# A change to a kernel

A Trainium2 kernel in Tile for eight cores. Each change is traced through the code before it is run; then its result is given, and at the end why.

## The inputs

From the reference program:

~~~python
kernel_name = 'mk_macaron_d1_jaxref_r4_8f3172'
~~~

The reference program's inputs, by name, type and shape, before any split over the cores:

~~~text
L0_attn_x: bfloat16 [2, 1024, 512]
L0_attn_w_qkv: bfloat16 [1536, 512]
L0_attn_w_out: bfloat16 [512, 512]
L0_attn_b_out: bfloat16 [512]
L0_ffn_gate_up_proj: bfloat16 [8, 704, 512]
L0_ffn_down_proj: bfloat16 [8, 512, 352]
L0_ffn_router_w: bfloat16 [8, 512]
~~~

## The kernel

This version passes the check below.

~~~python
from concourse import mybir, bass
from concourse.masks import make_identity, make_upper_triangular
from concourse.libnrt import PhysicalAddress, get_dma_mask_from_physical, logical_to_physical_core_id
from concourse.kernels.custom_comms.operand import DstId, remote_transfer
G8 = [list(range(8))]
BF = mybir.dt.bfloat16
F32 = mybir.dt.float32
I32 = mybir.dt.int32
ACT = mybir.ActivationFunctionType
ALU = mybir.AluOpType
AX = mybir.AxisListType
E, H, D = 8, 352, 512
W = 118
HS = (0, 118, 234)
C = 128
LIMIT = C
SCALE = float(32 ** -0.5)
SAFE = 40.0
UNSAFE_ABOVE = (SAFE / SCALE) ** 2
SHARD = ("core_a", "core_b", "hbm")
def input_shard_spec():
    return {
        "L0_attn_x": ("core_a", ("core_b", "hbm"), None),
        "L0_ffn_gate_up_proj": (SHARD, None, None),
        "L0_ffn_down_proj": (SHARD, None, None),
    }
def engine_split(arm, ranks, per):
    odd = arm.node_id_4 & 1
    base = arm.logical - arm.logical % 8
    ps = logical_to_physical_core_id(arm.logical, odd, trn_type="TRN2")
    taken, res = 0, []
    for r in ranks:
        pd = logical_to_physical_core_id(base + r, odd, trn_type="TRN2")
        free = get_dma_mask_from_physical(ps, pd) & ~taken
        mine = [e for e in range(16) if free >> e & 1][:per]
        assert len(mine) == per, (ps, pd, len(mine))
        m = sum(1 << e for e in mine)
        taken |= m
        res.append((r, PhysicalAddress.from_phys(pd), m))
    return res
def group4_send(tc, cc, sem, src_of, dst_of):
    for arm in tc.SwitchCoreId([mybir.EngineType.Pool]):
        me = arm.logical % 8
        grp = [me // 4 * 4 + i for i in range(4)]
        cc.remote_dma_fused([
            remote_transfer(
                dst_ids=[DstId(rid=pa.rid, pnc=pa.pnc)], dma_engine_mask=m,
                remote_sem=sem.sem, src=src_of(r % 4), dst=dst_of(me % 4))
            for r, pa, m in engine_split(arm, grp, 4)])
def kernel(tc, ins, outs):
    nc = tc.nc
    x_in = ins["L0_attn_x"]
    wqkv, wout, bout = ins["L0_attn_w_qkv"], ins["L0_attn_w_out"], ins["L0_attn_b_out"]
    gup, dpj, rw = ins["L0_ffn_gate_up_proj"], ins["L0_ffn_down_proj"], ins["L0_ffn_router_w"]
    out = outs[0]
    pid = nc.sync.partition_id()
    hg = pid % 4
    with tc.sbuf_pool(name="const", bufs=1) as cp, tc.sbuf_pool(name="work", bufs=2) as wp:
        guT = [cp.tile([128, 8, 4 * 2 * W], BF, name=f"guT{p}") for p in range(3)]
        dpT = [cp.tile([128, 8, 3 * 256], BF, name=f"dpT{i}") for i in range(2)]
        hA = [cp.tile([128, 4, 4, 128], BF, name=f"hA{t}") for t in range(2)]
        oA = [cp.tile([128, 4, 128], BF, name=f"oA{t}") for t in range(2)]
        gath = [cp.tile([128, 8, 512], BF, name=f"gath{i}") for i in range(2)]
        shared = [t[:] for t in guT + dpT + hA + oA + gath]
        coll_cm = tc.collective(replica_groups=G8, shared_outs=shared, sems=12)
        cc = coll_cm.__enter__()
        S_W, S_H, S_O, S_F, S_P = cc.sems[0:5], cc.sems[5:7], cc.sems[7:9], cc.sems[9:11], cc.sems[11]
        ld_cm = tc.sbuf_pool(name="ld", bufs=1)
        ld = ld_cm.__enter__()
        x0 = cp.tile([128, 2, 512], BF, name="x0")
        gp = [ld.tile([W, 2, 512], BF, name=f"gp{p}") for p in range(3)]
        dp0 = ld.tile([128, 4, 352], BF, name="dp0")
        rw0 = cp.tile([8, 512], BF, name="rw0")
        wq0 = ld.tile([128, 3, 512], BF, name="wq0")
        wo0 = ld.tile([128, 4, 512], BF, name="wo0")
        bo0 = cp.tile([1, 512], BF, name="bo0")
        xv = x_in[0].rearrange("(t p) d -> p t d", p=128)
        gv = gup[0].rearrange("(s h) d -> h s d", s=2)
        nc.sync.dma_start(out=x0[:, 0, :], in_=xv[:, 0, :])
        nc.scalar.dma_start(out=x0[:, 1, :], in_=xv[:, 1, :])
        nc.sync.dma_start(out=gp[0][:], in_=gv[HS[0]:HS[0] + W])
        nc.scalar.dma_start(out=rw0[:], in_=rw[:, :])
        for p in (1, 2):
            nc.sync.dma_start(out=gp[p][:], in_=gv[HS[p]:HS[p] + W])
        nc.sync.dma_start(out=dp0[:], in_=dpj[0].rearrange("(c p) h -> p c h", p=128))
        def late_loads():
            nc.gpsimd.tensor_copy(wq0[0:1, 0, 0:1], gu_mine[1][0:1, 0, 0, 0:1])
            nc.gpsimd.tensor_copy(wo0[0:1, 0, 0:1], gu_mine[1][0:1, 0, 0, 0:1])
            wq_v = wqkv[:, :].rearrange("(s r) d -> r s d", s=3)
            nc.sync.dma_start(out=wq0[:], in_=wq_v[bass.ds(hg * 128, 128)])
            nc.sync.dma_start(out=wo0[:], in_=wout[:, :].rearrange("(c p) d -> p c d", p=128))
            nc.sync.dma_start(out=bo0[:], in_=bout[:].rearrange("(a d) -> a d", a=1))
        ident = cp.tile([128, 128], BF, name="ident")
        make_identity(nc, ident[:])
        triu = cp.tile([128, 128], BF, name="triu")
        make_upper_triangular(nc, triu[:], val=1.0, diag=True)
        iota = cp.tile([128, C], BF, name="iota")
        nc.gpsimd.iota(iota[:], pattern=[[1, C]], base=1, channel_multiplier=0, allow_small_or_imprecise_dtypes=True)
        ones_row = cp.tile([1, 128], BF, name="ones_row")
        nc.vector.memset(ones_row[:], 1.0)
        ones_sq = cp.tile([128, 128], BF, name="ones_sq")
        nc.vector.memset(ones_sq[:], 1.0)
        mhalf = cp.tile([128, 1], F32, name="mhalf")
        nc.vector.memset(mhalf[:], -0.5)
        heads = cp.tile([128, 4], BF, name="heads")
        nc.vector.memset(heads[:], 0.0)
        for h in range(4):
            nc.vector.memset(heads[h * 32:(h + 1) * 32, h:h + 1], 1.0)
        gu_mine = [ld.tile([128, 4, 2, W], BF, name=f"gu_mine{p}") for p in range(3)]
        dp_mine = [ld.tile([128, 3, 256], BF, name=f"dp_mine{i}") for i in range(2)]
        for i in range(2):
            nc.vector.memset(dp_mine[i][:], 0.0)
        wqT = cp.tile([128, 4, 384], BF, name="wqT")
        woT = cp.tile([128, 4, 512], BF, name="woT")
        rwT = cp.tile([128, 4, 8], BF, name="rwT")
        res = [cp.tile([128, 512], F32, name=f"res{t}") for t in range(2)]
        acc = [cp.tile([128, 512], F32, name=f"acc{t}") for t in range(2)]
        fin = [cp.tile([128, 2, 256], BF, name=f"fin{i}") for i in range(2)]
        hT = cp.tile([128, 4, 256], BF, name="hT")
        hs = [cp.tile([128, 512], BF, name=f"h{t}") for t in range(2)]
        cw = [cp.tile([128, 8], F32, name=f"cw{t}") for t in range(2)]
        sel = [cp.tile([128, 8], BF, name=f"sel{t}") for t in range(2)]
        oh = [cp.tile([128, 8, C], BF, name=f"oh{t}") for t in range(2)]
        wo = [cp.tile([128, 8, C], BF, name=f"wo{t}") for t in range(2)]
        ohT = [cp.tile([128, 8, 128], BF, name=f"ohT{t}") for t in range(2)]
        keep = cp.tile([128, 1], F32, name="keep")
        def norm(src, h):
            st = wp.tile([128, 6], F32, name="bnst")
            nc.vector.bn_stats(out=st[:], in_=src)
            mv = wp.tile([128, 2], F32, name="mv")
            nc.vector.bn_aggr(out=mv[:], in_=st[:])
            ve = wp.tile([128, 1], F32, name="ve")
            nc.vector.tensor_scalar(ve[:], mv[:, 1:2], 1e-5, None, ALU.add)
            rs = wp.tile([128, 1], F32, name="rs")
            nc.gpsimd.tensor_tensor(rs[:], ve[:], mhalf[:], ALU.pow)
            nc.vector.tensor_scalar(h, src, mv[:, 0:1], rs[:], ALU.subtract, ALU.mult)
        def transpose4(dst, h, ps, tag):
            tp = ps.tile([128, 4, 128], BF, tag=tag, name="tph")
            for c in range(4):
                nc.tensor.transpose(tp[:, c, :], h[:, c * 128:(c + 1) * 128], ident[:])
            nc.vector.tensor_copy(dst, tp[:])
        def route(t, src, ps, tag, pertile):
            norm(src, hs[t][:])
            transpose4(hT[:, :, t * 128:(t + 1) * 128], hs[t], ps, tag)
            lp = ps.tile([128, 8], F32, tag=tag, name="lp")
            for c in range(4):
                nc.tensor.matmul(lp[:], hT[:, c, t * 128:(t + 1) * 128], rwT[:, c, :], start=c == 0, stop=c == 3)
            m8 = wp.tile([128, 8], F32, name="m8")
            nc.vector.max(m8[:], lp[:])
            nm = wp.tile([128, 1], F32, name="nm")
            nc.gpsimd.tensor_scalar(nm[:], m8[:, 0:1], -1.0, None, ALU.mult)
            mr = wp.tile([128, 8], F32, name="mr")
            nc.gpsimd.memset(mr[:], 3.0e38)
            nc.vector.tensor_copy(mr[:, 0:2], m8[:, 0:2])
            rp = wp.tile([128, 8], F32, name="rp")
            nc.vector.match_replace(rp[:], mr[:], lp[:], -3.0e38)
            nc.vector.tensor_tensor(sel[t][:], rp[:], lp[:], ALU.not_equal)
            ex = wp.tile([128, 8], F32, name="ex")
            nc.scalar.activation(ex[:], lp[:], ACT.Exp, bias=nm[:])
            sp = ps.tile([128, 8], F32, tag=tag, name="sp")
            before = 0 if pertile else t
            for u in range(before):
                nc.tensor.matmul(sp[:], ones_sq[:], sel[u][:], start=u == 0, stop=False)
            nc.tensor.matmul(sp[:], triu[:], sel[t][:], start=before == 0, stop=True)
            n = C // 2 if pertile else C
            ohv, wov = (a[t][:].rearrange("p a b -> p (a b)")[:, :8 * n].rearrange("p (a b) -> p a b", a=8) for a in (oh, wo))
            sl = wp.tile([128, 8], BF, name="sl")
            nc.vector.tensor_tensor(sl[:], sp[:], sel[t][:], ALU.mult)
            nc.vector.tensor_tensor(ohv, iota[:, :n].unsqueeze(1).to_broadcast([128, 8, n]), sl[:].unsqueeze(2).to_broadcast([128, 8, n]), ALU.is_equal)
            sm = wp.tile([128, 1], F32, name="sm")
            nc.vector.scalar_tensor_tensor(ex[:], ex[:], 1.0, sel[t][:], ALU.mult, ALU.mult, accum_out=sm[:])
            rc = wp.tile([128, 1], F32, name="rc")
            nc.vector.reciprocal(rc[:], sm[:])
            nc.vector.tensor_scalar(cw[t][:], ex[:], rc[:], 0.25, ALU.mult, ALU.mult)
            cwb = wp.tile([128, 8], BF, name="cwb")
            nc.vector.tensor_copy(cwb[:], cw[t][:])
            nc.gpsimd.tensor_tensor(wov, ohv, cwb[:].unsqueeze(2).to_broadcast([128, 8, n]), ALU.mult)
        def experts(psf, wf, wfb, base, pertile, on_sum):
            limit = C // 2 if pertile else LIMIT
            if pertile:
                hgt = [wfb.tile([128, 2, 8, C // 2], BF, name=f"hgt{c}") for c in range(4)]
            else:
                hg_ = [wfb.tile([128, 4, 4, C], BF, name=f"hg{i}") for i in range(2)]
            def picked(e, c):
                return hgt[c][:, :, e, :] if pertile else hg_[e // 4][:, c, e % 4, :]
            aT = [wfb.tile([128, 3, 2, C], BF, name=f"aT{i}") for i in range(4)]
            ysb = [[wfb.tile([128, 2, 256], BF, name=f"ysb{i}{j}") for j in range(4)] for i in range(2)]
            np_ = psf.tile([128, 2, 8], F32, tag="y", name="np")
            for t in range(2):
                nc.tensor.matmul(np_[:, t if pertile else 0, :], ones_sq[:], sel[t][:], start=t == 0 or pertile, stop=t == 1 or pertile)
            mxc = wf.tile([128, 1], F32, name="mxc")
            cnt = wf.tile([1, 1], I32, name="cnt")
            def gather_tile(t):
                for c in range(4):
                    g = psf.tile([128, 8, C // 2], F32, tag="gu", name="g", bufs=4)
                    nc.tensor.matmul(g[:].rearrange("p a b -> p (a b)"), hs[t][:, c * 128:(c + 1) * 128], oh[t][:].rearrange("p a b -> p (a b)")[:, :4 * C], start=True, stop=True)
                    if c % 2:
                        nc.vector.tensor_copy(hgt[c][:, t], g[:])
                    else:
                        nc.scalar.copy(hgt[c][:, t], g[:])
            if pertile:
                gather_tile(0)
                gather_tile(1)
            else:
                for i in range(2):
                    for c in range(4):
                        g = psf.tile([128, 4, C], F32, tag="gu", name="g", bufs=4)
                        for t in range(2):
                            nc.tensor.matmul(g[:].rearrange("p a b -> p (a b)"), hs[t][:, c * 128:(c + 1) * 128], oh[t][:, 4 * i:4 * i + 4, :].rearrange("p a b -> p (a b)"), start=t == 0, stop=t == 1)
                        if c % 2:
                            nc.vector.tensor_copy(hg_[i][:, c], g[:])
                        else:
                            nc.scalar.copy(hg_[i][:, c], g[:])
            if pertile:
                nc.vector.tensor_reduce(mxc[:], np_[:].rearrange("p a b -> p (a b)"), AX.X, ALU.max)
            else:
                nc.vector.tensor_reduce(mxc[:], np_[:, 0], AX.X, ALU.max)
            nc.vector.tensor_copy(cnt[:], mxc[0:1, :])
            nc.vector.tensor_scalar(keep[:], mxc[:], limit + 0.5, None, ALU.is_le)
            n = nc.values_load(cnt[:], min_val=0, max_val=256)
            with tc.If(n > limit):
                dense(base, wf, psf)
            def hidden(p, ep):
                gu = psf.tile([128, 2, 2, C], F32, tag="gu", name="gu", bufs=4)
                for e2 in range(2):
                    e = ep * 2 + e2
                    wg = guT[p][:, e, :].rearrange("q (c s w) -> q c s w", c=4, s=2)
                    for s in range(2):
                        for c in range(4):
                            nc.tensor.matmul(gu[:W, s, e2, :], wg[:, c, s, :], picked(e, c), start=c == 0, stop=c == 3)
                th = wf.tile([128, 2, C], F32, name="th")
                nc.scalar.activation(th[:W], gu[:W, 0], ACT.Tanh, scale=0.5)
                sg = wf.tile([128, 2, C], F32, name="sg")
                nc.vector.scalar_tensor_tensor(sg[:W], th[:W], 1.0, gu[:W, 0], ALU.add, ALU.mult)
                nc.vector.tensor_tensor(aT[ep][:W, p], sg[:W], gu[:W, 1], ALU.mult)
            def down(i, ep):
                y = psf.tile([128, 2, 256], F32, tag="y", name="y")
                for e2 in range(2):
                    e = ep * 2 + e2
                    wd = dpT[i][:, e, :].rearrange("q (p d) -> q p d", p=3)
                    for p in range(3):
                        nc.tensor.matmul(y[:, e2, :], aT[ep][:W, p, e2, :], wd[:W, p, :], start=p == 0, stop=p == 2)
                nc.scalar.copy(ysb[i][ep][:], y[:])
            accp = [psf.tile([128, 2, 256], F32, name=f"accp{t}", bufs=1) for t in range(2)]
            def scatter(i, t):
                for e in range(E):
                    nc.tensor.matmul(accp[t][:, i, :], ohT[t][:, e, :], ysb[i][e // 2][:, e % 2, :], start=e == 0, stop=e == 7)
            def scatter_tiles(i):
                for e in range(E):
                    for t in range(2):
                        r = slice(64 * t, 64 * t + 64)
                        nc.tensor.matmul(accp[t][:, i, :], ohT[0][r, e, :], ysb[i][e // 2][r, e % 2, :], start=e == 0, stop=e == 7)
            def combine_T():
                for t in range(2):
                    if t == 0 or not pertile:
                        tp = psf.tile([128, 8, 128], BF, tag="y", name="tpo")
                    for e in range(E):
                        if pertile:
                            nc.tensor.transpose(tp[64 * t:64 * t + 64, e, :], wo[t][:].rearrange("p a b -> p (a b)")[:, e * 64:e * 64 + 64], ident[:])
                        else:
                            nc.tensor.transpose(tp[:, e, :], wo[t][:, e, :], ident[:])
                    if not pertile:
                        nc.scalar.copy(ohT[t][:], tp[:])
                if pertile:
                    nc.scalar.copy(ohT[0][:], tp[:])
            if pertile:
                for p in range(3):
                    for ep in range(4):
                        hidden(p, ep)
                    if p == 0:
                        combine_T()
                for i in range(2):
                    for ep in range(4):
                        down(i, ep)
                for i in range(2):
                    scatter_tiles(i)
                for t in range(2):
                    on_sum(t, None, accp[t][:].rearrange("p a b -> p (a b)"))
            else:
                for ep in range(4):
                    for p in range(3):
                        hidden(p, ep)
                    if ep == 0:
                        combine_T()
                for i in range(2):
                    for ep in range(4):
                        down(i, ep)
                    for t in range(2):
                        scatter(i, t)
                        on_sum(t, i, accp[t][:, i, :])
        def dense(base, wf, psf):
            with tc.For_i(0, E, 1) as e:
                a = wf.tile([128, 3, 256], BF, name="ad", bufs=1)
                for p in range(3):
                    wg = guT[p][:, bass.ds(e, 1), :].rearrange("q a (c s w) -> q (a c) s w", c=4, s=2)
                    gu = psf.tile([128, 2, 256], F32, tag="gu", name="gud", bufs=4)
                    for s in range(2):
                        for c in range(4):
                            nc.tensor.matmul(gu[:W, s, :], wg[:, c, s, :], hT[:, c, :], start=c == 0, stop=c == 3)
                    th = wf.tile([128, 256], F32, name="thd", bufs=1)
                    nc.scalar.activation(th[:W], gu[:W, 0, :], ACT.Tanh, scale=0.5)
                    sg = wf.tile([128, 256], F32, name="sgd", bufs=1)
                    nc.vector.scalar_tensor_tensor(sg[:W], th[:W], 1.0, gu[:W, 0, :], ALU.add, ALU.mult)
                    nc.vector.tensor_tensor(a[:W, p, :], sg[:W], gu[:W, 1, :], ALU.mult)
                for t in range(2):
                    y = psf.tile([128, 2, 256], F32, tag="y", name="yd")
                    for i in range(2):
                        wd = dpT[i][:, bass.ds(e, 1), :].rearrange("q a (p d) -> q (a p) d", p=3)
                        for p in range(3):
                            nc.tensor.matmul(y[:, i, :], a[:W, p, t * 128:(t + 1) * 128], wd[:W, p, :], start=p == 0, stop=p == 2)
                    nc.vector.scalar_tensor_tensor(base[t][:], y[:].rearrange("p a b -> p (a b)"), cw[t][:, bass.ds(e, 1)], base[t][:], ALU.mult, ALU.add)
        hL = [cp.tile([128, 4, 128], BF, name=f"hL{t}") for t in range(2)]
        passed = cc.remote_sem_update_broadcast(S_P).ins
        with (
            tc.psum_pool(name="psf1", bufs=2) as psf,
            tc.sbuf_pool(name="wf1", bufs=3) as wf,
            tc.sbuf_pool(name="wfb1", bufs=1) as wfb,
        ):
            incs = []
            def send(i, dst, src):
                incs.append(cc.remote_dma_broadcast_einops(dst[:], src, remote_sem=S_W[i], repeat="R p f -> S p R f"))
            def gu_piece(p):
                for half in range(2):
                    tp = psf.tile([128, 2, 2, W], BF, tag="gu", name="tpg", bufs=4)
                    for c in range(2):
                        for s in range(2):
                            nc.tensor.transpose(tp[:, c, s, :], gp[p][:, s, (2 * half + c) * 128:(2 * half + c + 1) * 128], ident[:W, :W])
                    nc.scalar.copy(gu_mine[p][:, 2 * half:2 * half + 2], tp[:])
                send(p, guT[p], gu_mine[p][:].rearrange("q c s w -> q (c s w)"))
            gu_piece(0)
            tp = psf.tile([128, 4, 8], BF, tag="y", name="tpr")
            for c in range(4):
                nc.tensor.transpose(tp[:, c, :], rw0[:, c * 128:(c + 1) * 128], ident[:8, :8])
            nc.scalar.copy(rwT[:], tp[:])
            route(0, x0[:, 0, :], psf, "y", True)
            gu_piece(1)
            route(1, x0[:, 1, :], psf, "y", True)
            late_loads()
            gu_piece(2)
            for p in range(3):
                tp = psf.tile([128, 4, 128], BF, tag="gu", name="tpd", bufs=4)
                for t in range(4):
                    nc.tensor.transpose(tp[:W, t, :], dp0[:, t, HS[p]:HS[p] + W], ident[:])
                for i in range(2):
                    nc.scalar.copy(dp_mine[i][:W, p, :], tp[:W, 2 * i:2 * i + 2, :])
            for i in range(2):
                nc.vector.memset(dp_mine[i][0:2, 2, :], 0.0)
                send(3 + i, dpT[i], dp_mine[i][:].rearrange("q p d -> q (p d)"))
            for i in range(5):
                cc.wait_inc(S_W[i], incs[i], acquire=[(guT + dpT)[i][:]])
            cc.wait_inc(S_P, passed.remote_sem_inc(), acquire=[t[:] for t in hA + oA])
            for t in range(2):
                nc.gpsimd.tensor_copy(res[t][:], x0[:, t, :])
            sums = {}
            def first_sum(t, i, ps):
                sums[t] = ps
                if t == 0:
                    return
                with tc.manual_schedule(engines={mybir.EngineType.DVE}):
                    def add(t):
                        nc.vector.scalar_tensor_tensor(acc[t][:], sums[t], keep[:], res[t][:], ALU.mult, ALU.add)
                    def stats(t):
                        st = wf.tile([128, 6], F32, name="bnst1")
                        nc.vector.bn_stats(out=st[:], in_=acc[t][:])
                        mv = wf.tile([128, 2], F32, name="mv1")
                        nc.vector.bn_aggr(out=mv[:], in_=st[:])
                        ve = wf.tile([128, 1], F32, name="ve1")
                        nc.vector.tensor_scalar(ve[:], mv[:, 1:2], 1e-5, None, ALU.add)
                        rs = wf.tile([128, 1], F32, name="rs1")
                        nc.gpsimd.tensor_tensor(rs[:], ve[:], mhalf[:], ALU.pow)
                        return mv, rs
                    def scaled(t, mv, rs):
                        h = wf.tile([128, 512], BF, name="hln")
                        nc.vector.tensor_scalar(h[:], acc[t][:], mv[:, 0:1], rs[:], ALU.subtract, ALU.mult)
                        return h
                    def spread(t, h):
                        tp = psf.tile([128, 4, 128], BF, tag="y", name="tph")
                        for c in range(4):
                            nc.tensor.transpose(tp[:, c, :], h[:, c * 128:(c + 1) * 128], ident[:])
                        nc.scalar.copy(hL[t][:], tp[:])
                        src = hL[t][:].rearrange("p c t -> p (c t)")
                        group4_send(tc, cc, S_H[t], lambda r: src, lambda m: hA[t][:, m].rearrange("p c t -> p (c t)"))
                        cc.wait_inc(S_H[t], 16, acquire=[hA[t][:]])
                    add(0)
                    st0 = stats(0)
                    add(1)
                    h0 = scaled(0, *st0)
                    st1 = stats(1)
                    h1 = scaled(1, *st1)
                    spread(0, h0)
                    spread(1, h1)
            experts(psf, wf, wfb, res, True, first_sum)
            for c in range(4):
                tp = psf.tile([128, 7, 128], BF, tag="gu", name="tpw", bufs=4)
                for s in range(3):
                    nc.tensor.transpose(tp[:, s, :], wq0[:, s, c * 128:(c + 1) * 128], ident[:])
                for s in range(4):
                    nc.tensor.transpose(tp[:, 3 + s, :], wo0[:, s, c * 128:(c + 1) * 128], ident[:])
                nc.scalar.copy(wqT[:, c, :], tp[:, 0:3].rearrange("p a b -> p (a b)"))
                nc.scalar.copy(woT[:, c, :], tp[:, 3:7].rearrange("p a b -> p (a b)"))
        ld_cm.__exit__(None, None, None)
        qT = cp.tile([128, 2, 512], BF, name="qT")
        kT = cp.tile([128, 2, 512], BF, name="kT")
        va = cp.tile([128, 8, 4, 33], BF, name="va")
        nc.vector.memset(va[:, :, :, 32:33], 1.0)
        oT = [cp.tile([128, 4, 128], BF, name=f"oT{t}") for t in range(2)]
        def project(t, pss):
            ps = pss.tile([128, 512], F32, tag="m", name="pp", bufs=3)
            nc.tensor.matmul(ps[:], ones_row[:], bo0[:], start=True, stop=False)
            for g in range(4):
                nc.tensor.matmul(ps[:], oA[t][:, g, :], woT[:, g, :], start=False, stop=g == 3)
            nc.vector.tensor_tensor(res[t][:], ps[:], acc[t][:], ALU.add)
            route(t, res[t][:], pss, "r", False)
        with (
            tc.psum_pool(name="pss", bufs=2) as pss,
            tc.sbuf_pool(name="wa", bufs=2) as wa,
        ):
            def qk_half(t, i):
                ps = pss.tile([128, 512], F32, tag="sm", name="qk", bufs=3)
                for c in range(4):
                    nc.tensor.matmul(ps[:], wqT[:, c, i * 128:(i + 1) * 128], hA[t][:, :, c, :], start=c == 0, stop=c == 3)
                if i:
                    nc.scalar.copy(kT[:, t], ps[:])
                else:
                    nc.vector.tensor_copy(qT[:, t], ps[:])
            def v_half(t, jj):
                ps = pss.tile([128, 2, 128], F32, tag="sm", name="vp", bufs=3)
                for m in range(2):
                    for c in range(4):
                        nc.tensor.matmul(ps[:, m, :], hA[t][:, 2 * jj + m, c, :], wqT[:, c, 256:384], start=c == 0, stop=c == 3)
                nc.scalar.copy(va[:, t * 4 + 2 * jj:t * 4 + 2 * jj + 2, :, 0:32], ps[:].rearrange("p a (h d) -> p a h d", h=4))
            extra = {
                0: lambda: (qk_half(0, 1), qk_half(0, 0), v_half(0, 0), v_half(0, 1)),
                2: lambda: qk_half(1, 1),
                4: lambda: v_half(1, 0),
                6: lambda: v_half(1, 1),
                10: lambda: qk_half(1, 0),
                19: lambda: totals(0),
                22: lambda: joined(0, 0),
                23: lambda: joined(0, 1),
                24: lambda: joined(0, 2),
                25: lambda: (joined(0, 3), hand_over(0)),
            }
            osb = [wa.tile([128, 8, 2, 4, 2, 33], BF, name=f"osb{q}", bufs=1) for q in range(2)]
            ow = [wa.tile([128, 8, 4, 128], BF, name=f"ow{q}", bufs=1) for q in range(2)]
            em = {}
            def maxes(qc, kh, hp, qt):
                if (qc, kh, hp) not in em:
                    em[qc, kh, hp] = (wa.tile([128, 4, 2, 4], F32, name="mx", bufs=4), wa.tile([128, 4, 2, 4], F32, name="em", bufs=4))
                mx, e = em[qc, kh, hp]
                sms = []
                for h2 in range(2):
                    r = (hp * 2 + h2) * 32
                    sm = pss.tile([128, 4, 128], F32, tag="sm", name="sm", bufs=3)
                    nc.tensor.matmul(sm[:].rearrange("p a b -> p (a b)"), qT[r:r + 32, qc, qt * 128:(qt + 1) * 128], kT[r:r + 32, kh, :], start=True, stop=True)
                    sms.append(sm)
                for h2 in range(2):
                    nc.vector.tensor_reduce(mx[:, qt, h2, :], sms[h2][:], AX.X, ALU.max)
                if qt == 3:
                    nc.scalar.activation(e[:], mx[:], ACT.Exp, scale=-SCALE)
            def exps(qc, kt, hp):
                s = pss.tile([128, 2, 512], F32, tag="s", name="s")
                for h2 in range(2):
                    r = (hp * 2 + h2) * 32
                    nc.tensor.matmul(s[:, h2, :], kT[r:r + 32, kt // 4, kt % 4 * 128:kt % 4 * 128 + 128], qT[r:r + 32, qc, :], start=True, stop=True)
                p = wa.tile([128, 2, 512], BF, name="p", bufs=6)
                return s, p
            def pv(qc, kt, hp, p):
                o = pss.tile([128, 4, 2, 33], F32, tag="o", name="o", bufs=1)
                for qt in range(4):
                    for h2 in range(2):
                        nc.tensor.matmul(o[:, qt, h2, :], p[:, h2, qt * 128:(qt + 1) * 128], va[:, kt, hp * 2 + h2, :], start=True, stop=True)
                nc.scalar.copy(osb[qc][:, kt, hp], o[:])
            def weigh(qc, kt, hp, eng):
                ob = osb[qc][:, kt, hp]
                w = wa.tile([128, 4, 2], F32, name="w", bufs=6)
                eng.tensor_tensor(w[:], ob[:, :, :, 32], em[qc, kt // 4, hp][1][:, :, :, kt % 4], ALU.mult)
                dst = ow[qc][:, kt].rearrange("p t (h d) -> p t h d", h=4)[:, :, hp * 2:hp * 2 + 2, :]
                eng.tensor_tensor(dst, ob[:, :, :, 0:32], w[:].unsqueeze(3).to_broadcast([128, 4, 2, 32]), ALU.mult)
            prs = [wa.tile([128, 4, 128], F32, name=f"prs{q}", bufs=1) for q in range(2)]
            def totals(qc):
                lt = wa.tile([128, 4, 4], F32, name="lt")
                for hp in range(2):
                    nc.vector.tensor_reduce(lt[:, :, 2 * hp:2 * hp + 2], osb[qc][:, :, hp, :, :, 32].rearrange("p k t h -> p t h k"), AX.X, ALU.add)
                rl = wa.tile([128, 4, 4], F32, name="rl")
                nc.vector.reciprocal(rl[:], lt[:])
                rx = wa.tile([128, 4, 4, 32], BF, name="rx")
                nc.gpsimd.tensor_copy(rx[:], rl[:].unsqueeze(3).to_broadcast([128, 4, 4, 32]))
                pr = pss.tile([128, 4, 128], F32, tag="sm", name="prl", bufs=3)
                for qt in range(4):
                    nc.tensor.matmul(pr[:, qt, :], rx[:, qt].rearrange("p h d -> p (h d)"), ident[:], start=True, stop=True)
                nc.scalar.copy(prs[qc][:], pr[:])
            def joined(qc, qt):
                pj = pss.tile([128, 128], F32, tag="sm", name="pj", bufs=3)
                for kt in range(8):
                    nc.tensor.matmul(pj[:], ow[qc][:, kt, qt, :], ident[:], start=kt == 0, stop=kt == 7)
                nc.vector.tensor_tensor(oT[qc][:, qt], pj[:], prs[qc][:, qt], ALU.mult)
            def hand_over(qc):
                group4_send(tc, cc, S_O[qc], lambda r: oT[qc][:, r, :], lambda m: oA[qc][:, m, :])
                cc.wait_inc(S_O[qc], 16, acquire=[oA[qc][:]])
            lag = []
            def drain(n):
                while len(lag) > n:
                    qc, kt, hp, p = lag.pop(0)
                    pv(qc, kt, hp, p)
                    if hp == 0:
                        weigh(qc, kt, hp, nc.gpsimd)
                    if hp == 0 and kt % 4 == 3:
                        for k in range(kt - 3, kt + 1):
                            weigh(qc, k, 1, nc.vector if qc == 1 and kt == 7 else nc.gpsimd)
            with tc.manual_schedule(engines={mybir.EngineType.PE, mybir.EngineType.Activation}):
                step = 0
                for qc in range(2):
                    for kh in range(2):
                        for hp in (1, 0):
                            for j in range(4):
                                extra.pop(step, lambda: None)()
                                s, p = exps(qc, kh * 4 + j, hp)
                                maxes(qc, kh, 1 - hp, j)
                                nc.scalar.activation(p[:], s[:], ACT.Exp, scale=SCALE)
                                lag.append((qc, kh * 4 + j, hp, p))
                                drain(2)
                                step += 1
                drain(0)
                totals(1)
                for qt in range(4):
                    joined(1, qt)
            hand_over(1)
        with tc.psum_pool(name="psp", bufs=2) as pss:
            project(0, pss)
            project(1, pss)
        ov = out[:, :, :].rearrange("b s d -> (b s) d").rearrange("(r t p) d -> p r t d", p=128, t=2)
        with (
            tc.psum_pool(name="psf2", bufs=2) as psf,
            tc.sbuf_pool(name="wf2", bufs=3) as wf,
            tc.sbuf_pool(name="wfb2", bufs=1) as wfb,
        ):
            def second_sum(t, i, ps):
                nc.vector.scalar_tensor_tensor(fin[i][:, t, :], ps, keep[:], res[t][:, i * 256:(i + 1) * 256], ALU.mult, ALU.add)
                if t == 1:
                    inc = cc.remote_dma_broadcast_einops(gath[i][:], fin[i][:].rearrange("p t d -> p (t d)"), remote_sem=S_F[i], repeat="R p f -> S p R f")
                    cc.wait_inc(S_F[i], inc, acquire=[gath[i][:]])
                    for u in range(2):
                        eng = nc.sync if u else nc.scalar
                        eng.dma_start(out=ov[:, :, u, i * 256:(i + 1) * 256], in_=gath[i][:].rearrange("p r (t d) -> p r t d", t=2)[:, :, u, :])
            experts(psf, wf, wfb, res, False, second_sum)
        coll_cm.__exit__(None, None, None)
~~~

## The check

Each version is built for the chip and then run in the instruction-level simulator with its race detector on. The run must end, and the outputs must be finite and agree with the reference within bounds. A version can fail by a data race, a semaphore race, a deadlock, NaN or inf, wrong values, a read of memory that it has not written, or a refusal by the build. The simulator fills memory that was never written with NaN and refuses most reads of bytes that still belong to an earlier tile. Tile gives a tile its slot at its first write; tiles of one tag take their slots in the order in which the code first writes them, while other ready work may be reordered; a deadlock over slots is found when the kernel is built.

## Change 1, to the kernel above

~~~diff
--- before.py
+++ after.py
@@ -416,7 +416,7 @@
             tc.sbuf_pool(name="wa", bufs=2) as wa,
         ):
             def qk_half(t, i):
-                ps = pss.tile([128, 512], F32, tag="sm", name="qk", bufs=3)
+                ps = pss.tile([128, 512], F32, tag="o", name="qk")
                 for c in range(4):
                     nc.tensor.matmul(ps[:], wqT[:, c, i * 128:(i + 1) * 128], hA[t][:, :, c, :], start=c == 0, stop=c == 3)
                 if i:
@@ -424,7 +424,7 @@
                 else:
                     nc.vector.tensor_copy(qT[:, t], ps[:])
             def v_half(t, jj):
-                ps = pss.tile([128, 2, 128], F32, tag="sm", name="vp", bufs=3)
+                ps = pss.tile([128, 2, 128], F32, tag="o", name="vp")
                 for m in range(2):
                     for c in range(4):
                         nc.tensor.matmul(ps[:, m, :], hA[t][:, 2 * jj + m, c, :], wqT[:, c, 256:384], start=c == 0, stop=c == 3)
@@ -451,13 +451,11 @@
                 sms = []
                 for h2 in range(2):
                     r = (hp * 2 + h2) * 32
-                    sm = pss.tile([128, 4, 128], F32, tag="sm", name="sm", bufs=3)
+                    sm = pss.tile([128, 4, 128], F32, tag="sm", name="sm")
                     nc.tensor.matmul(sm[:].rearrange("p a b -> p (a b)"), qT[r:r + 32, qc, qt * 128:(qt + 1) * 128], kT[r:r + 32, kh, :], start=True, stop=True)
                     sms.append(sm)
                 for h2 in range(2):
                     nc.vector.tensor_reduce(mx[:, qt, h2, :], sms[h2][:], AX.X, ALU.max)
-                if qt == 3:
-                    nc.scalar.activation(e[:], mx[:], ACT.Exp, scale=-SCALE)
             def exps(qc, kt, hp):
                 s = pss.tile([128, 2, 512], F32, tag="s", name="s")
                 for h2 in range(2):
@@ -466,7 +464,7 @@
                 p = wa.tile([128, 2, 512], BF, name="p", bufs=6)
                 return s, p
             def pv(qc, kt, hp, p):
-                o = pss.tile([128, 4, 2, 33], F32, tag="o", name="o", bufs=1)
+                o = pss.tile([128, 4, 2, 33], F32, tag="o", name="o")
                 for qt in range(4):
                     for h2 in range(2):
                         nc.tensor.matmul(o[:, qt, h2, :], p[:, h2, qt * 128:(qt + 1) * 128], va[:, kt, hp * 2 + h2, :], start=True, stop=True)
@@ -486,18 +484,21 @@
                 nc.vector.reciprocal(rl[:], lt[:])
                 rx = wa.tile([128, 4, 4, 32], BF, name="rx")
                 nc.gpsimd.tensor_copy(rx[:], rl[:].unsqueeze(3).to_broadcast([128, 4, 4, 32]))
-                pr = pss.tile([128, 4, 128], F32, tag="sm", name="prl", bufs=3)
+                pr = pss.tile([128, 4, 128], F32, tag="o", name="prl")
                 for qt in range(4):
                     nc.tensor.matmul(pr[:, qt, :], rx[:, qt].rearrange("p h d -> p (h d)"), ident[:], start=True, stop=True)
                 nc.scalar.copy(prs[qc][:], pr[:])
             def joined(qc, qt):
-                pj = pss.tile([128, 128], F32, tag="sm", name="pj", bufs=3)
+                pj = pss.tile([128, 128], F32, tag="o", name="pj")
                 for kt in range(8):
                     nc.tensor.matmul(pj[:], ow[qc][:, kt, qt, :], ident[:], start=kt == 0, stop=kt == 7)
                 nc.vector.tensor_tensor(oT[qc][:, qt], pj[:], prs[qc][:, qt], ALU.mult)
             def hand_over(qc):
                 group4_send(tc, cc, S_O[qc], lambda r: oT[qc][:, r, :], lambda m: oA[qc][:, m, :])
                 cc.wait_inc(S_O[qc], 16, acquire=[oA[qc][:]])
+            def exp_max(qc, kh, hp):
+                mx, e = em[qc, kh, hp]
+                nc.scalar.activation(e[:], mx[:], ACT.Exp, scale=-SCALE)
             lag = []
             def drain(n):
                 while len(lag) > n:
@@ -505,9 +506,12 @@
                     pv(qc, kt, hp, p)
                     if hp == 0:
                         weigh(qc, kt, hp, nc.gpsimd)
-                    if hp == 0 and kt % 4 == 3:
-                        for k in range(kt - 3, kt + 1):
-                            weigh(qc, k, 1, nc.vector if qc == 1 and kt == 7 else nc.gpsimd)
+                        g, j = kt // 4, kt % 4
+                        if qc * 2 + g > 0:
+                            weigh((qc * 2 + g - 1) // 2, (g + 1) % 2 * 4 + j, 1, nc.gpsimd)
+                        if (qc, kt) == (1, 7):
+                            for k in range(4, 8):
+                                weigh(1, k, 1, nc.vector)
             with tc.manual_schedule(engines={mybir.EngineType.PE, mybir.EngineType.Activation}):
                 step = 0
                 for qc in range(2):
@@ -519,8 +523,11 @@
                                 maxes(qc, kh, 1 - hp, j)
                                 nc.scalar.activation(p[:], s[:], ACT.Exp, scale=SCALE)
                                 lag.append((qc, kh * 4 + j, hp, p))
+                                if step % 4 == 1 and step > 4:
+                                    exp_max((step - 2) // 16, (step - 2) // 8 % 2, (step - 2) // 4 % 2)
                                 drain(2)
                                 step += 1
+                exp_max(1, 1, 1)
                 drain(0)
                 totals(1)
                 for qt in range(4):
~~~

### Trace

1. Hunks in order.
 - `qk_half`: tile `qk` moves from tag "sm" (bufs=3) to tag "o", with the pool default bufs=2.
 - `v_half`: tile `vp` makes the same move.
 - `maxes`: tile `sm` keeps tag "sm" but drops to bufs=2; the `if qt == 3` activation that writes `e` is removed.
 - `pv`: tile `o` goes from bufs=1 to 2.
 - `totals` and `joined`: `pr` and `pj` move from "sm" to "o".
 - New function `exp_max(qc, kh, hp)` writes `e` from `mx`.
 - `drain`: the four hp=1 `weigh` calls at the end of a group become one per item, for the previous group, plus four for the last group on the vector engine.
 - Main loop: `exp_max` is called at `step % 4 == 1 and step > 4`, and once as `exp_max(1, 1, 1)` before `drain(0)`.
 The table `extra` is in no hunk, so its steps 19 and 22 to 25 stand.

2. PSUM space. Tag "s" is `[128, 2, 512]` F32, 4096 bytes, so 2 banks times 2 slots = 4. Tag "sm" is 2048 bytes, 1 bank times 2 = 2. Tag "o" has its largest tile at 512 × 4 = 2048 bytes, 1 bank times 2 = 2. The sum is 8 banks, and the Trainium skill's PSUM page gives 8 per partition. Before the change it was 4 + 3 + 1 = 8. It fits.

3. Does every matmul into a tile of tag "o" stay in one bank? `o` is 4 × 2 × 33 × 4 = 1056 bytes, `vp` is 1024, `pj` 512, `qk` and `pr` 2048. Each is at most one bank, and each slot is a bank of its own.

4. Could two slots of "sm" block PE? `maxes` writes two `sm` tiles, then issues two DVE reductions. The next call's first `sm` needs the older one reduced. The reductions need only those matmuls and an `mx` slot, so nothing later in PE order is needed. In "o", each tile is drained by a scalar copy or a DVE operation coded right after its matmuls: `qk_half`, `v_half`, `pv`, `totals` by `nc.scalar.copy(prs[qc][:], pr[:])`, `joined` by the multiply into `oT`. In the fixed Activation order these copies follow their producers and precede the tile two places later. No cycle shows.

5. Which `mx` does each `exp_max` take? Number the blocks b = 4·qc + 2·kh + (0 for hp=1, 1 for hp=0); block b covers steps 4b to 4b+3, and `maxes(qc, kh, 1 - hp, j)` there fills hp 0 for even b and hp 1 for odd b. At step 5: (5−2)=3 gives (0, 0, 0), which is block 0's. At step 9: 7 gives (0, 0, 1), block 1's. At step 17: 15 gives (0, 1, 1), block 3's. At step 29: 27 gives (1, 1, 0), block 6's. The last call (1, 1, 1) is block 7's. All eight are covered, each after its four `maxes` trips.

6. Is `e` written before `weigh` with hp=0 reads it? `drain(2)` pops at step s the item of step s−2. The first hp=0 item is step 4, popped at step 6, and `exp_max(0, 0, 0)` ran at step 5. The middle case: step 20 is popped at 22, and the hp=0 `em` of block 4 was written at step 21. The last: step 28 is popped at 30, after step 29. This closes.

7. Slots for `em`: bufs=4. `e` of odd block b is now last read in the drains of block b+2, up to step 4b+13; block b+4's `e` needs a slot at step 4(b+5)+1 = 4b+21. The reads come first in the code.

8. Coverage of the moved `weigh`. For an hp=0 item, `g, j = kt // 4, kt % 4` and G = qc·2+g. G=0 does nothing. G=1 weighs (0, 0+j, 1). G=2 weighs `(2 - 1) // 2` = 0 and `(0 + 1) % 2 * 4 + j` = 4+j, hp 1. G=3 weighs (1, j, 1). Item (1, 7) adds (1, 4..7, 1) on DVE, whose `em[1, 1, 1]` was written before `drain(0)`. Every hp=1 piece is written once.

9. Are they written before `joined` reads them? `joined(0, qt)` runs `nc.tensor.matmul(pj[:], ow[qc][:, kt, qt, :], ident[:], start=kt == 0, stop=kt == 7)` for all eight kt, over all 128 columns, so both head pairs. `extra` puts it at steps 22, 23, 24, 25.
 G=2 is qc=1, kh=0, hp=0, block 5, steps 20 to 23. These items are popped at steps 22, 23, 24, 25. So `weigh(0, 4, 1)` is coded in step 22's drain, `weigh(0, 5, 1)` in step 23's, (0, 6) in 24's and (0, 7) in 25's.
 In a step, `extra.pop(step, lambda: None)()` is the first statement and `drain(2)` nearly the last. At step 22 `joined(0, 0)` therefore reads `ow[0][:, 4..7, 0, 64:128]` before any instruction has written them. At step 23 kt 5 to 7 are missing, at 24 kt 6 and 7, at 25 kt 7.

10. Does some other line write those bytes earlier? `ow` is written only through `dst` in `weigh`; there is no memset of it. It is one tile per qc (`name=f"ow{q}", bufs=1`), with its slot taken at the first write, an hp=0 piece of kt 0. In the old code the four hp=1 calls came in the drain of item (0, 7, 0), step 15, popped at step 17, ahead of step 22. That cover is gone, and `extra` did not move.

11. Does dependency tracking rescue it? Dependencies follow trace order: the later `weigh` becomes a write after the read by `joined`, so it is held behind the matmul instead of in front of it. PE is under `manual_schedule`, so `joined` also keeps its place there. No race and no deadlock follows; the matmul reads bytes nobody has put there, on every schedule. The pool `wa` opens after `ld`, `wf1` and `wfb1` closed, so the bytes may be old tile data or the NaN filling; either is an unwritten read.

12. Remaining places. `totals(0)` at step 19 reads column 32 of `osb[0]`, whose last piece (0, 7, 0) is filled by `pv` at step 17. `totals(1)` and `joined(1, qt)` follow `drain(0)`, which has coded every `weigh` for qc=1. Both are sound. GpSimd `weigh` touches only SBUF (`osb`, `em`, `w`, `ow`).

13. Weighing: bank count, `em` indices and slot order hold. The certain fault is step 9: attention for the first query half is joined before four hp=1 pieces exist. It should be met as a read of never-written or foreign bytes at `joined(0, 0)`; NaN in an output would be only the next consequence. The forecast is a refused read.

Verdict before the run: it reads memory that it has not written, or goes out of bounds (chance of passing: 3 in 100).

### Result

The version read memory that it had not written, or went out of bounds.

~~~text
concourse.bass_interp.WorkerFailure: Worker process crashed during simulation: 1 (exit code 1), 2 (exit code 1), 3 (exit code 1), 4 (exit code 1), 5 (exit code 1), 6 (exit code 1), 7 (exit code 1), 8 (exit code 1)
Worker 1 raised RuntimeError: Attempt to read data for sbuf tensor ow0_2011 (id: 155) accessed memory that's potentially conflicting with
- gu_mine2_161 (line 109, id: 35)
(The other workers' errors are in this exception's `raised`, and on stderr.)
~~~

## Trying a fix

Step 9 found this fault: the message's ow0_2011 is `ow[0]`, read by `joined(0, ...)` while the unwritten parts still carry bytes of gu_mine2_161 from the closed pool `ld`. All four joins need `weigh(0, 7, 1)`, coded in step 25's drain, so they must start at step 26.

~~~diff
--- before.py
+++ after.py
@@ -437,8 +437,8 @@
                 10: lambda: qk_half(1, 0),
                 19: lambda: totals(0),
-                22: lambda: joined(0, 0),
-                23: lambda: joined(0, 1),
-                24: lambda: joined(0, 2),
-                25: lambda: (joined(0, 3), hand_over(0)),
+                26: lambda: joined(0, 0),
+                27: lambda: joined(0, 1),
+                28: lambda: joined(0, 2),
+                29: lambda: (joined(0, 3), hand_over(0)),
             }
             osb = [wa.tile([128, 8, 2, 4, 2, 33], BF, name=f"osb{q}", bufs=1) for q in range(2)]
~~~

From step 26 every piece of `ow[0]` has its write coded earlier, and the loop's 32 steps still reach 29. Tag "o" keeps two slots, each drained by a copy or multiply that needs no later matmul. The banks stay at 8. `hand_over(0)` still precedes `hand_over(1)` and `project(0)`. The remaining risk is a slot deadlock or a second fault hidden by the first, and it looks small. Chance of passing: 90 in 100.

The patched version passed the check.

The run confirms that starting the joins at step 26 cures the fault; the patched version was not run on a chip. The joins and `hand_over(0)` are coded four steps later. "so they must start at step 26" holds only while the `weigh` calls stay where the change put them and `extra` runs before `drain`; earlier writes would also do. No other place needs mending.

## Why change 1 failed

The rule is the stated check: most reads of bytes still belonging to an earlier tile are refused, the matmul's read of `ow[0]` in `joined` among them. Dependencies follow the order of the code, so a write coded after its reader cannot supply it. Before the change, one drain at step 17 wrote all four halves, ahead of the same `extra` entries.

A chip's result would be harmed: by the code the matmul precedes the writes, so attention would take in leftover bytes (not run).

The trace in hindsight. The forecast was right. Step 9 decided it, with step 10 showing that no other line writes those bytes; its step counts recount correctly.

One loose wording: step 4 says "`qk_half`, `v_half`, `pv`, `totals` by `nc.scalar.copy(prs[qc][:], pr[:])`". That copy belongs to `totals` alone, and `qk_half` with i = 0 drains by `nc.vector.tensor_copy(qT[:, t], ps[:])`. The verdict does not rest on it.

Step 11 left open whether the bytes were "old tile data or the NaN filling". The run showed the former. Step 12's finding that the remaining places are sound agrees with the pass of the patched version, which changed only the steps of the four joins and of `hand_over(0)`.

To carry over. When a change delays some writes of a tile to later items of a lagged software pipeline, recompute the step at which each write is issued and compare it with every fixed-step reader, counting which comes first within one step.
